# A change to a kernel

A Trainium2 kernel in raw Bass. Each change is traced through the code before it is run; then its result is given, and at the end why.

## The inputs

From the reference program:

~~~python
kernel_name = 'mk_xattn_ffn_d1_seqx_r2_d04c1f'
~~~

The reference program's inputs, by name, type and shape:

~~~text
x: float32 [8, 512, 512]
ctx_1024: float32 [8, 77, 512]
mask_BxSxS2_bk1: bool [8, 512, 77]
L0_xattn_W_merge: float32 [512, 512]
L0_xattn_b_merge: float32 [512]
L0_ffn_sim_matrix: float32 [512, 16]
L0_ffn_gates: float32 [16]
L0_ffn_q_proj: float32 [16, 512, 64]
L0_ffn_k_proj: float32 [16, 512, 64]
L0_ffn_v_proj: float32 [16, 512, 64]
L0_ffn_o_proj: float32 [16, 64, 512]
~~~

## The kernel

This version passes the check below. Parts that the changes do not touch are left out, as marked.

~~~python
from contextlib import ExitStack
import concourse.bass as bass
from concourse import mybir
ALU = mybir.AluOpType
ACT = mybir.ActivationFunctionType
AX = mybir.AxisListType
F32 = mybir.dt.float32
F32R = mybir.dt.float32r
U8 = mybir.dt.uint8
P = 128
NEG_INF = -1.0e9
CAUSAL_FILL = -1.0e30
LN_EPS = 1e-5
NORM_FLOOR = 1e-12
HEAD_SCALE = 0.125
# ... lines 16 to 23 left out
PROJECT_AT = {13: (0, 0), 15: (0, 1), 17: (1, 0), 18: (1, 1), 21: (2, 0), 23: (2, 1), 25: (3, 0), 26: (3, 1)}
STATS_SLOT, NORM_SLOT, H_T_SLOT, LOGITS_SLOT = 0, 1, 3, 4
LOGITS_T_SLOT = 5
class Seq:
    def __init__(self):
        self.base, self.k, self.static = 0, 0, 0
    def step(self):
        self.k += 1
        return self.base + self.k
# ... lines 33 to 40 left out
    def leave(self, per, turns):
        assert self.k == per, (self.k, per)
        self.base = self.static = self.first + per * turns
        self.k = 0
def products(a, b):
    return ((a[0], b[0]), (a[0], b[1]), (a[1], b[0]))
def cross_attention_then_experts_kernel(nc, x, ctx_in, mask, merge_t, bias, sim, gates, w_qkv, w_o, out):
    B, S, D = x.shape
    C = ctx_in.shape[1]
    E = sim.shape[1]
    DH = w_qkv.shape[2] // E // 3
    TILES = S // P
    KC = D // P
    Q3 = 3 * DH
    PAIRS = E // 2
    SLOTS = TILES * PAIRS
    OC = E * DH // P
    HALF = OC // 2
    CP = C + 1
    CE = CP + CP % 2
    assert TILES == 4 and KC == 4 and PAIRS == 8 and DH == 64 and SLOTS == 32 and B == 8
    W_COLS = w_qkv.shape[1] * w_qkv.shape[2]
    W_PIECE = W_COLS // B
    REV_TOP = float(E)
    x2_dram = nc.dram_tensor("x2_scratch", (B, S, D), F32, kind="Internal").ap()
    whole = ExitStack()
    with whole:
# ... lines 68 to 72 left out
            def sem(name):
                return stack.enter_context(nc.semaphore(name))
# ... lines 75 to 77 left out
        sb, _, sem, pair = alloc(whole)
        Wqkv = pair("Wqkv", [P, W_COLS])
        simn = pair("simn", [P, KC, E])
        ident = sb("ident", [P, P])
        ident_r = sb("ident_r", [P, P], F32R)
        causal_r = sb("causal_r", [P, P], F32R)
        rev = sb("rev", [P, E])
        neg_sig = sb("neg_sig", [P, E])
        neg_half = sb("neg_half", [P, TILES])
        const_ready = sem("const_ready")
        first = ExitStack()
        with first:
            sb, ps, sem, pair = alloc(first)
            X = [sb(f"X{p}", [P, TILES, D]) for p in range(2)]
            XR = [sb(f"XR{p}", [P, TILES, D]) for p in range(2)]
            CTX = [sb(f"CTX{p}", [C, D]) for p in range(2)]
            ctx = [pair(f"ctx{p}", [CP, D]) for p in range(2)]
            MASK = [sb(f"MASK{p}", [P, TILES, C], U8) for p in range(2)]
            ctx_centred = sb("ctx_centred", [C, D])
            ctxT = pair("ctxT", [P, KC, CE])
            xT = [pair(f"xT{p}", [P, S]) for p in range(2)]
            scoresT = sb("scoresT", [CE, S])
            keep = sb("keep", [P, TILES, C])
            fill = sb("fill", [P, TILES, C])
            scores = sb("scores", [P, TILES, C])
            E_un = sb("E_un", [P, TILES, C])
            att_f = sb("att_f", [P, TILES, CE])
            att = pair("att", [P, TILES, CE])
            G = pair("G", [CP, D])
            mergeT = pair("mergeT", [P, KC, D])
            stage = sb("stage", [P, W_PIECE])
            sim_f = sb("sim_f", [P, KC, E])
            sim_sq = sb("sim_sq", [P, KC, E])
            sim_ss = sb("sim_ss", [P, E])
            sim_rn = sb("sim_rn", [P, E])
            half_e = sb("half_e", [P, E])
            ones_f = sb("ones_f", [P, P])
            gate_e = sb("gate_e", [P, E])
            bias_f = sb("bias_f", [1, D])
            bias_p = pair("bias_p", [1, D])
            causal_f = sb("causal_f", [P, P])
# ... lines 119 to 122 left out
            ctx_mean = sb("ctx_mean", [C, 2])
            neg_max = sb("neg_max", [P, TILES])
            row_sum = sb("row_sum", [P, TILES])
# ... lines 126 to 128 left out
            psST = ps("psST")
            psS = ps("psS")
            psG = ps("psG")
            psX2 = [ps(f"psX2{p}") for p in range(2)]
            psCT_v = psCT[:, 0:KC * CE].rearrange("p (c k) -> p c k", c=KC)
            psS_v = psS[:, 0:TILES * CE].rearrange("p (t k) -> p t k", t=TILES)
            ld_x = [sem(f"ld_x{p}") for p in range(2)]
            ld_ctx = [sem(f"ld_ctx{p}") for p in range(2)]
            ld_mask = [sem(f"ld_mask{p}") for p in range(2)]
            ld_w = sem("ld_w")
            ld_merge = sem("ld_merge")
            ld_sim = sem("ld_sim")
            ld_gates = sem("ld_gates")
            ld_bias = sem("ld_bias")
            st_x2 = [sem(f"st_x2{p}") for p in range(2)]
            bias_placed = sem("bias_placed")
            pool_init = sem("pool_init")
            dve_init = sem("dve_init")
            act_init = sem("act_init")
            sim_normed = sem("sim_normed")
            sim_summed = sem("sim_summed")
            merge_hi = sem("merge_hi")
            merge_lo = sem("merge_lo")
            w_hi = sem("w_hi")
            w_lo = sem("w_lo")
# ... lines 154 to 159 stand in the diff
            xT_moved = sem("xT_moved")
            xT_hi = sem("xT_hi")
            xT_lo = sem("xT_lo")
            xT_used = sem("xT_used")
            scoresT_out = sem("scoresT_out")
            scores_moved = sem("scores_moved")
            scores_read = sem("scores_read")
            mask_ready = sem("mask_ready")
            var_ready = sem("var_ready")
            scale_ready = sem("scale_ready")
            max_ready = sem("max_ready")
            exp_done = sem("exp_done")
            inv_ready = sem("inv_ready")
            att_scaled = sem("att_scaled")
            att_hi = sem("att_hi")
            att_lo = sem("att_lo")
            G_summed = sem("G_summed")
            G_hi = sem("G_hi")
            G_lo = sem("G_lo")
            resid_kept = sem("resid_kept")
            x2_summed = sem("x2_summed")
# ... lines 181 to 200 stand in the diff
                @block.sync
                def _(sp):
                    def tiles_of(dram, i):
                        return dram[bass.ds(i, 1)].rearrange("b (t p) d -> p (b t) d", p=P)
                    sp.dma_start(CTX[0][:], ctx_in[0]).then_inc(ld_ctx[0], 16)
                    sp.dma_start(X[0][:], tiles_of(x, 0)).then_inc(ld_x[0], 16)
                    sp.dma_start(sim_f[:], sim.rearrange("(c p) e -> p c e", p=P)).then_inc(ld_sim, 16)
                    sp.dma_start(MASK[0][:], tiles_of(mask, 0)).then_inc(ld_mask[0], 16)
                    sp.dma_start(gate_e[:], gates.partition_broadcast(P)).then_inc(ld_gates, 16)
                    sp.dma_start(bias_f[:], bias).then_inc(ld_bias, 16)
                    sp.dma_start(CTX[1][:], ctx_in[1]).then_inc(ld_ctx[1], 16)
                    sp.dma_start(X[1][:], tiles_of(x, 1)).then_inc(ld_x[1], 16)
                    sp.dma_start(MASK[1][:], tiles_of(mask, 1)).then_inc(ld_mask[1], 16)
# ... lines 214 to 246 stand in the diff
                @block.gpsimd
                def _(pool):
                    pool.memset(neg_half[:], -0.5).then_inc(pool_init, 1)
                    pool.memset(half_e[:], -0.5).then_inc(pool_init, 1)
                    pool.memset(ones_f[:], 1.0).then_inc(pool_init, 1)
                    pool.wait_ge(pool_init, 3)
                    pool.affine_select(out=ident[:], in_=ones_f[:], compare_op=ALU.is_equal, fill=0.0, base=0,
                                       pattern=[[-1, P]], channel_multiplier=1).then_inc(pool_init, 1)
                    pool.memset(causal_f[:], 0.0).then_inc(pool_init, 1)
                    pool.wait_ge(pool_init, 5)
                    pool.affine_select(out=causal_f[:], in_=causal_f[:], compare_op=ALU.is_ge, fill=CAUSAL_FILL,
                                       base=0, pattern=[[-1, P]], channel_multiplier=1).then_inc(pool_init, 1)
                    pool.iota(rev[:], pattern=[[-1, E]], base=E, channel_multiplier=0,
                              allow_small_or_imprecise_dtypes=True).then_inc(pool_init, 1)
                    def power(m, p):
                        pool.wait_ge(var_ready, m + 1)
                        pool.tensor_tensor(row_scale[p][:], var_in[:], neg_half[:], ALU.pow).then_inc(scale_ready, 1)
# ... lines 264 to 302 stand in the diff
                            act.wait_ge(xT_used, KC * i + c - 1)
                        act.activation(xT[c % 2][0][:], psXT[c % 2][:], ACT.Copy).then_inc(xT_hi, 1)
                    def split_ahead(m):
                        act.wait_ge(ctxT_moved, m + 1)
                        if from_batch(m, 1):
                            act.wait_ge(xT_used, KC * m)
# ... lines 309 to 315 stand in the diff
                                act.activation(E_un[:, t, :], scores[:, t, :], ACT.Exp, bias=neg_max[:, t:t + 1],
                                               accum_out=row_sum[:, t:t + 1]).then_inc(exp_done, 1)
                        if score:
                            split_x(i, 2)
                        if back:
                            act.wait_ge(inv_ready, i)
                            if from_batch(i, 2):
                                act.wait_ge(att_lo, i - 1)
                                act.wait_ge(G_summed, i - 1)
                            for t in range(TILES):
                                last = act.activation(att_f[:, t, 0:C], E_un[:, t, :], ACT.Copy,
                                                      scale=row_inv[:, t:t + 1])
                            last.then_inc(att_scaled, 1)
                            act.wait_ge(att_scaled, i)
# ... lines 330 to 367 stand in the diff
                    own = Seq()
                    def link(ins):
                        ins.then_inc(dve_own, 1)
# ... lines 371 to 384 stand in the diff
                        dve.drain()
                        for t in range(TILES):
                            last = dve.bn_aggr(mv[:, t, :], stats[:, t, :])
                        link(last)
                        if from_batch(m, 1):
                            dve.wait_ge(scale_ready, m)
                        dve.tensor_scalar(var_in[:], mv[:, :, 1], LN_EPS, float(D), ALU.add, ALU.mult
                                          ).then_inc(var_ready, 1)
                    def split_x(i, c):
                        dve.wait_ge(xT_hi, KC * i + c + 1)
                        lo(xT[c % 2][1][:], psXT[c % 2][:], xT[c % 2][0][:], xT_lo)
                    def split_ahead(m):
                        dve.wait_ge(ctxT_hi, m + 1)
                        lo(ctxT[1][:, :, 0:C], psCT_v[:, :, 0:C], ctxT[0][:, :, 0:C], ctxT_lo)
                        split_x(m, 0)
                        split_x(m, 1)
                    def mask_scores(i, p):
                        dve.wait_ge(scores_moved, i + 1)
                        dve.wait_ge(scale_ready, i + 1)
                        dve.wait_ge(mask_ready, i + 1)
                        if from_batch(i, 1):
                            dve.wait_ge(exp_done, TILES * i)
                        for t in range(TILES):
                            last = dve.scalar_tensor_tensor(
                                out=scores[:, t, :], in0=psS_v[:, t, 0:C], scalar=row_scale[p][:, t:t + 1],
                                in1=keep[:, t, :], op0=ALU.mult, op1=ALU.mult)
                        last.then_inc(scores_read, 1)
# ... lines 412 to 433 stand in the diff
                        if score:
# ... lines 435 to 470 stand in the diff
                        pe.wait_ge(centred, m + 1)
                        if from_batch(m, 1):
                            pe.wait_ge(ctxT_lo, m)
                        for c in range(KC):
                            last = pe.transpose(psCT_v[:, c, 0:C], ctx_centred[:, c * P:(c + 1) * P],
                                                ident[0:C, 0:C])
                        last.then_inc(ctxT_moved, 1)
                    def move_x(m, p, c):
                        if c == 0:
                            pe.wait_ge(ld_x[p], 16 * turns(m, p))
                        if from_batch(m, 1) or c >= 2:
                            pe.wait_ge(xT_lo, KC * m + c - 1)
                        for t in range(TILES):
                            last = pe.transpose(psXT[c % 2][:, t * P:(t + 1) * P], X[p][:, t, c * P:(c + 1) * P],
                                                ident[:])
                        last.then_inc(xT_moved, 1)
                    def sum_scores(i, c):
                        pe.wait_ge(xT_lo, KC * i + c + 1)
                        if c == 0:
# ... lines 490 to 511 stand in the diff
                            pe.wait_ge(att_lo, i)
# ... lines 513 to 520 stand in the diff
                                                     start=(t == 0 and n == 0), stop=(t == TILES - 1 and n == 2))
                            last.then_inc(G_summed, 1)
                        if score:
                            pe.wait_ge(scoresT_out, i + 1)
                            if from_batch(i, 1):
                                pe.wait_ge(scores_read, i)
                            for t in range(TILES):
                                last = pe.transpose(psS_v[:, t, 0:C], scoresT[0:C, t * P:(t + 1) * P],
# ... lines 529 to 554 stand in the diff
def experts_block(nc, whole, alloc, x2_dram, w_o, out, Wqkv, simn, ident, ident_r, causal_r, rev, neg_sig,
                  neg_half, const_ready, sizes):
    B, S, D, E, DH, TILES, KC, Q3, PAIRS, SLOTS, OC, HALF = sizes
    N_TILES = B * TILES
    PW = 2 * Q3
    GK = 32 + E
    sb, ps, sem, pair = alloc(whole)
    Wo = pair("Wo", [P, OC, D])
    X2 = sb("X2", [P, D])
    H = sb("H", [P, D])
    hT = [pair(f"hT{p}", [P, D]) for p in range(2)]
# ... lines 566 to 577 left out
    resid = [sb(f"resid{p}", [P, D]) for p in range(2)]
    RW = [sb(f"RW{p}", [P, E]) for p in range(2)]
    RW_all = sb("RW_all", [P, N_TILES * E])
# ... lines 581 to 589 left out
    logit = sb("logit", [P, E])
    rank = sb("rank", [P, E])
    pick1 = sb("pick1", [P, E])
    picks = sb("picks", [P, E])
    other = sb("other", [P, E])
    active = sb("active", [P, E])
# ... lines 596 to 633 left out
    LOOP = B - 3
    def bodies(eng, body, seqs):
# ... lines 636 to 643 left out
        body(B - 1, True, True, False)
        body(B, False, True, False)
    def job_lists(k, b, qkv, attn, last_prep):
        j, g = divmod(k, PAIRS)
        prepare = qkv and (last_prep or j < TILES - 1)
        return j, g, prepare
# ... lines 650 to 660 left out
    with nc.Block() as block:
        @block.sync
        def _(sp):
            sp.dma_start(X2[:], x2_dram[0, 0:P, :]).then_inc(x2_in, 16)
# ... lines 665 to 668 left out
            def row(dram, b, t):
                return dram.rearrange("b (t p) d -> (b t) p d", p=P)[bass.ds(TILES * b + t, 1)].rearrange(
# ... lines 671 to 674 left out
            def load_resid(b, i):
                if not isinstance(b, int) or TILES * (b - 1) + i >= 2:
                    sp.wait_ge(y_out[i % 2], 16 * (2 * (b - 1) + i // 2))
                sp.dma_start(resid[i % 2][:], row(x2_dram, b - 1, i)).then_inc(res_in[i % 2], 16)
            def body(b, qkv, attn, prep):
                for j in range(TILES):
                    if qkv and (prep or j < TILES - 1):
                        sp.wait_ge(h_ready, TILES * b + j + 1)
                        sp.dma_start(X2[:], row(x2_dram, b, j + 1)).then_inc(x2_in, 16)
# ... lines 684 to 701 left out
        def _(pool):
            def powers(t, p):
                pool.wait_ge(pow_asked, t + 1)
                pool.tensor_tensor(pow_out[p][:], pow_in[:], neg_half[:, 0:2], ALU.pow).then_inc(pow_done, 1)
            def keep_gates(t, p):
                pool.wait_ge(rw_ready, t + 1)
                pool.tensor_copy(RW_all[:, bass.ds(t * E, E)], RW[p][:]).then_inc(rw_kept, 1)
# ... lines 709 to 716 left out
            for sign, base in (None, None), (1, 0), (-1, DH - 1):
                for p in range(2):
                    for row in (0, 32):
                        rows = probs[p][row:row + E, :].rearrange("k (c m) -> k c m", m=P)
# ... lines 721 to 733 left out
            def body(b, qkv, attn, prep):
                for k in range(SLOTS):
                    j, g, prepare = job_lists(k, b, qkv, attn, prep)
# ... lines 737 to 739 left out
                    if not attn and k % WO_EVERY == 0:
                        n = k // WO_EVERY
                        pool.wait_ge(wo_hi, n + 1)
                        pool.tensor_tensor(Wo[1][:, n, :], mixed_f[n % 2][:].rearrange("p a l -> p (a l)"),
                                           Wo[0][:, n, :].bitcast(F32), ALU.subtract).then_inc(wo_lo, 1)
                    if attn and k in GATES_AT:
# ... lines 746 to 752 left out
                        pool.tensor_tensor(twice, rw, inv, ALU.mult).then_inc(gates_divided, 1)
                    if attn and k in MIX_AT:
# ... lines 755 to 757 left out
                        pool.tensor_tensor(mixedT[1][:, pair_of, :], mixed_f[u % 2][:],
                                           mixedT[0][:, pair_of, :].bitcast(F32), ALU.subtract).then_inc(mix_lo, 1)
# ... lines 760 to 763 left out
        def _(act):
            moves = Seq()
            def copy_h(t, p):
                if not isinstance(t, int) or t >= 2:
                    act.wait_ge(qkv_summed, PAIRS * (t - 1))
                act.wait_ge(moved, moves.step())
                act.activation(hT[p][0][:], psT[moves.bank()][:], ACT.Copy).then_inc(moved_hi, 1)
            def gate(t):
                act.wait_ge(gate_in_ready, t + 1)
                act.activation(gate_exp[:], gate_in[:], ACT.Exp).then_inc(gate_exp_ready, 1)
            def copy_logits():
                act.wait_ge(moved, moves.step())
                act.activation(logitT[0:E, :], psT[moves.bank()][0:E, 0:P], ACT.Copy).then_inc(moved_hi, 1)
# ... lines 777 to 780 left out
            def body(b, qkv, attn, prep):
                for k in range(SLOTS):
                    j, g, prepare = job_lists(k, b, qkv, attn, prep)
# ... lines 784 to 791 left out
                    if attn and k in PROBS_T_AT:
# ... lines 793 to 797 left out
                        act.activation(keys_of(probsT[i // 2][0], i),
                                       psT[moves.bank()][:, 0:(i + 1) * P].rearrange("p (s l) -> p s l", l=P),
                                       ACT.Copy).then_inc(moved_hi, 1)
                    i = tile_copies(k, qkv, attn)
                    if i is not None:
# ... lines 803 to 809 left out
                        act.activation(qkT[0][:, :, i * P:(i + 1) * P], src, ACT.Copy).then_inc(moved_hi, 1)
                        act.activation(V[0][:, i, :, :], v_twice(i), ACT.Copy).then_inc(v_hi, 1)
# ... lines 812 to 817 left out
                    if attn and k in MIX_AT:
                        h, u = MIX_AT[k]
                        act.wait_ge(moved_lo, moves.step())
# ... lines 821 to 824 left out
                        act.activation(mixedT[0][:, 2 * u:2 * u + 2, :], mixed_f[u % 2][:], ACT.Copy).then_inc(mix_hi, 1)
                    if prepare and g == LOGITS_SLOT:
                        copy_logits()
                    if attn and k in SCORES_AT:
# ... lines 829 to 832 left out
                        act.activation(probs[i % 2][:, 0:(i + 1) * P], psM[:, 0:(i + 1) * P], ACT.Exp,
                                       bias=neg_mx[i % 2][:, 1:2], scale=HEAD_SCALE,
                                       accum_out=p_sum[i % 2][:]).then_inc(exp_done, 1)
                    if attn and k in VALUES_AT:
                        h = VALUES_AT[k]
                        act.wait_ge(valued, 2 * (b - 1) + h + 1)
                        act.activation(attT[h][:], psM[:, 0:2 * P], ACT.Copy).then_inc(attT_out, 1)
# ... lines 840 to 843 left out
        def _(dve):
            own, moves, his = Seq(), Seq(), Seq()
            def link(ins):
                ins.then_inc(own2, 1)
                dve.wait_ge(own2, own.step())
            def lo(dst, cols, dst_hi, view=None):
                moves.step()
                bank = psT[moves.bank()]
                src = bank[:, cols] if view is None else view(bank)
                dve.wait_ge(moved_hi, his.step())
                dve.tensor_tensor(dst, src, dst_hi.bitcast(F32), ALU.subtract).then_inc(moved_lo, 1)
            def row_stats(t):
                dve.wait_ge(x2_in, 16 * (t + 1))
                dve.bn_stats(stats[:], X2[:])
                dve.drain()
                link(dve.bn_aggr(mv[:], stats[:]))
                link(dve.tensor_scalar(pow_tmp[:, 0:1], mv[:, 1:2], LN_EPS, None, ALU.add))
                link(dve.reciprocal(pow_tmp[:, 1:2], pow_tmp[:, 0:1]))
                link(dve.scalar_tensor_tensor(out=pow_tmp[:, 1:2], in0=mv[:, 1:2], scalar=float(D),
                                              in1=pow_tmp[:, 1:2], op0=ALU.mult, op1=ALU.mult))
                dve.tensor_copy(pow_in[:, 0:1], pow_tmp[:, 0:1])
                dve.tensor_scalar(pow_in[:, 1:2], pow_tmp[:, 1:2], NORM_FLOOR ** 2, None, ALU.max
                                  ).then_inc(pow_asked, 1)
# ... lines 867 to 913 left out
            def body(b, qkv, attn, prep):
                for k in range(SLOTS):
                    j, g, prepare = job_lists(k, b, qkv, attn, prep)
# ... lines 917 to 999 left out
        def _(pe):
# ... lines 1001 to 1028 left out
            def body(b, qkv, attn, prep):
# ... lines 1030 to 1032 left out
                for k in range(SLOTS):
                    j, g, prepare = job_lists(k, b, qkv, attn, prep)
# ... lines 1035 to 1123 left out
                    if attn and k in PROJECT_AT:
                        i, part = PROJECT_AT[k]
# ... lines 1126 to 1138 left out
def kernel(x, ctx_1024, mask_BxSxS2_bk1, L0_xattn_W_merge, L0_xattn_b_merge, L0_ffn_sim_matrix, L0_ffn_gates,
# ... lines 1140 to 1144 left out
    E, D, DH = L0_ffn_q_proj.shape
# ... lines 1146 to 1172 left out
~~~

## The check

Each version is built for the chip and then run in the instruction-level simulator with its race detector on. The run must end, and the outputs must be finite and agree with the reference within bounds. A version can fail by a data race, a semaphore race, a deadlock, NaN or inf, wrong values, a read of memory that it has not written, or a refusal by the build. The simulator fills memory that was never written with NaN and refuses most reads of bytes that still belong to an earlier tile.

## Change 1, to the kernel above

~~~diff
--- before.py
+++ after.py
@@ -154,6 +154,7 @@
             ctx_hi = sem("ctx_hi")
             ctx_lo = sem("ctx_lo")
             centred = sem("centred")
+            ctx_summed = sem("ctx_summed")
             ctxT_moved = sem("ctxT_moved")
             ctxT_hi = sem("ctxT_hi")
             ctxT_lo = sem("ctxT_lo")
@@ -181,20 +182,22 @@
             x2_added = sem("x2_added")
             dve_own = sem("dve_own")
             def steps(eng, step, own=None, per=0):
-                step(0, 0, True, True, False)
-                step(1, 1, True, True, True)
+                step(0, 0, True, True, False, False)
+                step(1, 1, True, True, True, False)
                 with eng.Fori(0, (B - 4) // 2) as n:
                     if own:
                         own.enter(n, per)
                     for p in range(2):
-                        step(2 * n + 2 + p, p, True, True, True)
+                        step(2 * n + 2 + p, p, True, True, True, True)
                     if own:
                         own.leave(per, (B - 4) // 2)
-                step(B - 2, 0, True, True, True)
-                step(B - 1, 1, True, False, True)
-                step(B, 0, False, False, True)
+                step(B - 2, 0, True, True, True, True)
+                step(B - 1, 1, True, False, True, True)
+                step(B, 0, False, False, True, True)
+                step(B + 1, 1, False, False, False, True)
             def turns(i, p):
                 return i // 2 + 1 if isinstance(i, int) else (i - p) // 2 + 1
+            FREE = 2
             def from_batch(i, least):
                 return not isinstance(i, int) or i >= least
             with nc.Block() as block:
@@ -214,33 +217,32 @@
                     sp.dma_start(XR[1][:].rearrange("p t d -> p (t d)"), merge_t).then_inc(ld_merge, 16)
                     sp.wait_ge(act_init, 1)
                     sp.dma_start(G[0][C:CP, :].bitcast(F32), bias_p[0][:].bitcast(F32)).then_inc(bias_placed, 16)
-                    sp.wait_ge(dve_init, 1)
+                    sp.wait_ge(dve_init, 2)
                     sp.dma_start(G[1][C:CP, :].bitcast(F32), bias_p[1][:].bitcast(F32)).then_inc(bias_placed, 16)
                     w_flat = w_qkv.rearrange("p c n -> p (c n)")
-                    def step(i, p, score, ahead, back):
-                        j = i - 1
+                    def step(i, p, score, ahead, back, tail):
                         if score:
                             if from_batch(i, 1):
                                 sp.wait_ge(w_hi, i)
                                 sp.wait_ge(w_lo, i)
                             sp.dma_start(stage[:], w_flat[:, bass.ds(i * W_PIECE, W_PIECE)]).then_inc(ld_w, 16)
+                        if tail:
+                            for h in range(2):
+                                sp.wait_ge(x2_added, FREE + TILES * (i - 2) + 2 * h + 2)
+                                dst = x2_dram.rearrange("b (h t p) d -> (b h) p t d", p=P, h=2)
+                                sp.dma_start(dst[bass.ds(2 * (i - 2) + h, 1)].rearrange("a p t d -> p (a t) d"),
+                                             XR[p][:, 2 * h:2 * h + 2, :]).then_inc(st_x2[p], 16)
                         if ahead and not (isinstance(i, int) and i + 2 >= B):
-                            sp.wait_ge(centred, i + 1)
-                            sp.wait_ge(ctx_lo, i + 1)
-                            sp.dma_start(CTX[p][:], ctx_in[bass.ds(i + 2, 1)].rearrange("b c d -> (b c) d")
-                                         ).then_inc(ld_ctx[p], 16)
                             sp.wait_ge(xT_moved, KC * (i + 1))
                             sp.wait_ge(resid_kept, i + 1)
                             sp.wait_ge(var_ready, i + 1)
+                            sp.wait_ge(mask_ready, i + 1)
+                            sp.wait_ge(centred, i + 1)
+                            sp.wait_ge(ctx_lo, i + 1)
                             sp.dma_start(X[p][:], tiles_of(x, i + 2)).then_inc(ld_x[p], 16)
-                            sp.wait_ge(mask_ready, i + 1)
                             sp.dma_start(MASK[p][:], tiles_of(mask, i + 2)).then_inc(ld_mask[p], 16)
-                        if back:
-                            for h in range(2):
-                                sp.wait_ge(x2_added, TILES * j + 2 * h + 2)
-                                dst = x2_dram.rearrange("b (h t p) d -> (b h) p t d", p=P, h=2)
-                                sp.dma_start(dst[bass.ds(2 * j + h, 1)].rearrange("a p t d -> p (a t) d"),
-                                             XR[1 - p][:, 2 * h:2 * h + 2, :]).then_inc(st_x2[1 - p], 16)
+                            sp.dma_start(CTX[p][:], ctx_in[bass.ds(i + 2, 1)].rearrange("b c d -> (b c) d")
+                                         ).then_inc(ld_ctx[p], 16)
                     steps(sp, step)
                     for p in range(2):
                         sp.wait_ge(st_x2[p], 16 * B)
@@ -264,39 +266,32 @@
                     def masks(i, p):
                         pool.tensor_scalar(keep[:], MASK[p][:], -1.0, 1.0, ALU.mult, ALU.add)
                         pool.tensor_scalar(fill[:], MASK[p][:], NEG_INF, None, ALU.mult).then_inc(mask_ready, 1)
-                    def step(i, p, score, ahead, back):
+                    def step(i, p, score, ahead, back, tail):
+                        if score:
+                            pool.wait_ge(ld_mask[p], 16 * turns(i, p))
                         if back:
                             pool.wait_ge(att_hi, i)
                             pool.tensor_tensor(att[1][:], att_f[:], att[0][:].bitcast(F32), ALU.subtract
                                                ).then_inc(att_lo, 1)
                         if score:
-                            pool.wait_ge(ld_mask[p], 16 * turns(i, p))
-                            pool.wait_ge(ctx_hi, i + 1)
-                            if from_batch(i, 1):
-                                pool.wait_ge(max_ready, i)
-                            pool.tensor_tensor(ctx[p][1][0:C, :], CTX[p][:], ctx[p][0][0:C, :].bitcast(F32),
-                                               ALU.subtract).then_inc(ctx_lo, 1)
                             masks(i, p)
-                        if ahead:
-                            power(i + 1, 1 - p)
-                        if score:
                             pool.wait_ge(w_hi, i + 1)
                             dst = bass.ds(i * W_PIECE, W_PIECE)
                             pool.tensor_tensor(Wqkv[1][:, dst], stage[:], Wqkv[0][:, dst].bitcast(F32),
                                                ALU.subtract).then_inc(w_lo, 1)
+                        if ahead:
+                            power(i + 1, 1 - p)
+                        if score:
+                            pool.wait_ge(ctx_hi, i + 1)
+                            pool.tensor_tensor(ctx[p][1][0:C, :], CTX[p][:], ctx[p][0][0:C, :].bitcast(F32),
+                                               ALU.subtract).then_inc(ctx_lo, 1)
+                        if isinstance(i, int) and i == 0:
+                            pool.wait_ge(sim_summed, 2)
+                            pool.tensor_tensor(sim_rn[:], sim_ss[:], half_e[:], ALU.pow).then_inc(sim_normed, 1)
                     power(0, 0)
-                    pool.wait_ge(sim_summed, 2)
-                    pool.tensor_tensor(sim_rn[:], sim_ss[:], half_e[:], ALU.pow).then_inc(sim_normed, 1)
                     steps(pool, step)
                 @block.scalar
                 def _(act):
-                    act.wait_ge(ld_bias, 16)
-                    act.activation(bias_p[0][:], bias_f[:], ACT.Copy).then_inc(act_init, 1)
-                    act.wait_ge(ld_gates, 16)
-                    act.activation(gate_e[:], gate_e[:], ACT.Exp, scale=-1.0).then_inc(act_init, 1)
-                    act.wait_ge(pool_init, 6)
-                    act.activation(ident_r[:], ident[:], ACT.Copy).then_inc(const_ready, 1)
-                    act.activation(causal_r[:], causal_f[:], ACT.Copy).then_inc(const_ready, 1)
                     def split_x(i, c):
                         act.wait_ge(xT_moved, KC * i + c + 1)
                         if from_batch(i, 1) or c >= 2:
@@ -309,7 +304,16 @@
                         act.activation(ctxT[0][:, :, 0:C], psCT_v[:, :, 0:C], ACT.Copy).then_inc(ctxT_hi, 1)
                         split_x(m, 0)
                         split_x(m, 1)
-                    def step(i, p, score, ahead, back):
+                    def centre(m, p):
+                        act.wait_ge(ld_ctx[p], 16 * turns(m, p))
+                        if from_batch(m, 1):
+                            act.wait_ge(ctxT_moved, m)
+                        act.activation(ctx_centred[:], CTX[p][:], ACT.Copy, scale=-1.0 / D, accum_out=ctx_mean[:, 0:1]
+                                       ).then_inc(ctx_summed, 1)
+                        act.wait_ge(ctx_summed, m + 1)
+                        act.activation(ctx_centred[:], CTX[p][:], ACT.Identity, bias=ctx_mean[:, 0:1]
+                                       ).then_inc(centred, 1)
+                    def step(i, p, score, ahead, back, tail):
                         if back:
                             act.wait_ge(max_ready, i)
                             for t in range(TILES):
@@ -330,38 +334,50 @@
                             act.activation(att[0][:], att_f[:], ACT.Copy).then_inc(att_hi, 1)
                         if score:
                             split_x(i, 3)
-                            act.wait_ge(ld_ctx[p], 16 * turns(i, p))
-                            if from_batch(i, 2):
-                                act.wait_ge(x2_summed, TILES * (i - 1))
-                            else:
-                                act.wait_ge(dve_init, 2)
-                            act.activation(ctx[p][0][0:C, :], CTX[p][:], ACT.Copy).then_inc(ctx_hi, 1)
+                        if ahead:
+                            centre(i + 1, 1 - p)
+                        if score:
                             act.wait_ge(xT_used, KC * (i + 1))
                             if from_batch(i, 1):
                                 act.wait_ge(scores_moved, i)
                             act.activation(scoresT[:], psST[0:CE, :], ACT.Copy).then_inc(scoresT_out, 1)
+                            act.wait_ge(ld_w, 16 * (i + 1))
+                            dst = bass.ds(i * W_PIECE, W_PIECE)
+                            act.activation(Wqkv[0][:, dst], stage[:], ACT.Copy).then_inc(w_hi, 1)
+                        if back:
+                            act.wait_ge(G_summed, i)
+                            if from_batch(i, 2):
+                                act.wait_ge(x2_summed, TILES * (i - 1))
+                            act.activation(G[0][0:C, :], psG[0:C, :], ACT.Copy).then_inc(G_hi, 1)
+                        if score:
+                            if from_batch(i, 2):
+                                act.wait_ge(x2_summed, TILES * (i - 1))
+                            else:
+                                act.wait_ge(dve_init, 1)
+                            act.activation(ctx[p][0][0:C, :], CTX[p][:], ACT.Copy).then_inc(ctx_hi, 1)
+                        if isinstance(i, int) and i == 0:
+                            act.wait_ge(ld_merge, 16)
+                            act.activation(mergeT[0][:], XR[1][:], ACT.Copy).then_inc(merge_hi, 1)
+                        if ahead:
+                            split_ahead(i + 1)
+                        if score:
                             if from_batch(i, 2):
                                 act.wait_ge(st_x2[p], 32 * (turns(i, p) - 1))
                             elif i == 1:
                                 act.wait_ge(merge_lo, 1)
                             act.activation(XR[p][:], X[p][:], ACT.Copy).then_inc(resid_kept, 1)
-                        if back:
-                            act.wait_ge(G_summed, i)
-                            if from_batch(i, 2):
-                                act.wait_ge(x2_summed, TILES * (i - 1))
-                            act.activation(G[0][0:C, :], psG[0:C, :], ACT.Copy).then_inc(G_hi, 1)
-                        if isinstance(i, int) and i == 0:
-                            act.wait_ge(ld_merge, 16)
-                            act.activation(mergeT[0][:], XR[1][:], ACT.Copy).then_inc(merge_hi, 1)
+                        if isinstance(i, int) and i == 1:
                             act.wait_ge(sim_normed, 2)
                             act.activation(simn[0][:], sim_f[:], ACT.Copy).then_inc(sim_normed, 1)
-                        if ahead:
-                            split_ahead(i + 1)
-                        if score:
-                            act.wait_ge(ld_w, 16 * (i + 1))
-                            dst = bass.ds(i * W_PIECE, W_PIECE)
-                            act.activation(Wqkv[0][:, dst], stage[:], ACT.Copy).then_inc(w_hi, 1)
+                    centre(0, 0)
                     split_ahead(0)
+                    act.wait_ge(ld_bias, 16)
+                    act.activation(bias_p[0][:], bias_f[:], ACT.Copy).then_inc(act_init, 1)
+                    act.wait_ge(ld_gates, 16)
+                    act.activation(gate_e[:], gate_e[:], ACT.Exp, scale=-1.0).then_inc(act_init, 1)
+                    act.wait_ge(pool_init, 6)
+                    act.activation(ident_r[:], ident[:], ACT.Copy).then_inc(const_ready, 1)
+                    act.activation(causal_r[:], causal_f[:], ACT.Copy).then_inc(const_ready, 1)
                     steps(act, step)
                 @block.vector
                 def _(dve):
@@ -371,14 +387,7 @@
                         dve.wait_ge(dve_own, own.step())
                     def lo(dst, src, hi, signal):
                         dve.tensor_tensor(dst, src, hi.bitcast(F32), ALU.subtract).then_inc(signal, 1)
-                    def prepare(m, p):
-                        dve.wait_ge(ld_ctx[p], 16 * turns(m, p))
-                        link(dve.tensor_reduce(ctx_mean[:, 0:1], CTX[p][:], AX.X, ALU.add))
-                        link(dve.tensor_scalar(ctx_mean[:, 1:2], ctx_mean[:, 0:1], -1.0 / D, None, ALU.mult))
-                        if from_batch(m, 1):
-                            dve.wait_ge(ctxT_moved, m)
-                        dve.tensor_scalar(ctx_centred[:], CTX[p][:], ctx_mean[:, 1:2], None, ALU.add
-                                          ).then_inc(centred, 1)
+                    def row_stats(m, p):
                         dve.wait_ge(ld_x[p], 16 * turns(m, p))
                         for t in range(TILES):
                             dve.bn_stats(stats[:, t, :], X[p][:, t, :])
@@ -412,22 +421,36 @@
                         dve.wait_ge(scores_read, i + 1)
                         link(dve.tensor_tensor(scores[:], scores[:], fill[:], ALU.add))
                         dve.tensor_reduce(neg_max[:], scores[:], AX.X, ALU.max, negate=True).then_inc(max_ready, 1)
-                    def step(i, p, score, ahead, back):
-                        q = 1 - p
-                        j = i - 1
+                    def add_residual(i, p, t):
+                        dve.wait_ge(x2_summed, TILES * (i - 2) + t + 1)
+                        dve.wait_ge(resid_kept, i - 1)
+                        dve.tensor_tensor(XR[p][:, t, :], psX2[t % 2][:], XR[p][:, t, :], ALU.add
+                                          ).then_inc(x2_added, 1)
+                    def step(i, p, score, ahead, back, tail):
                         if back:
                             dve.wait_ge(exp_done, TILES * i)
                             dve.reciprocal(row_inv[:], row_sum[:]).then_inc(inv_ready, 1)
                         if score:
                             split_x(i, 2)
+                        if tail:
+                            add_residual(i, p, 0)
+                        if score:
                             split_x(i, 3)
+                        if tail:
+                            for t in range(1, 3):
+                                add_residual(i, p, t)
                         if isinstance(i, int) and i == 0:
+                            dve.wait_ge(ld_sim, 16)
+                            dve.tensor_tensor(sim_sq[:], sim_f[:], sim_f[:], ALU.mult).then_inc(dve_init, 1)
+                            dve.wait_ge(sim_summed, 1)
+                            dve.tensor_scalar(sim_ss[:], psG[:, 0:E], NORM_FLOOR ** 2, None, ALU.max
+                                              ).then_inc(sim_summed, 1)
                             dve.wait_ge(merge_hi, 1)
                             lo(mergeT[1][:], XR[1][:], mergeT[0][:], merge_lo)
-                            dve.wait_ge(sim_normed, 3)
-                            lo(simn[1][:], sim_f[:], simn[0][:], const_ready)
                         if ahead:
-                            prepare(i + 1, q)
+                            row_stats(i + 1, 1 - p)
+                        if tail:
+                            add_residual(i, p, 3)
                         if back:
                             dve.wait_ge(G_hi, i)
                             lo(G[1][0:C, :], psG[0:C, :], G[0][0:C, :], G_lo)
@@ -435,36 +458,28 @@
                             mask_scores(i, p)
                         if ahead:
                             split_ahead(i + 1)
-                        if back:
-                            dve.wait_ge(resid_kept, i)
-                            for t in range(TILES):
-                                dve.wait_ge(x2_summed, TILES * j + t + 1)
-                                dve.tensor_tensor(XR[q][:, t, :], psX2[t % 2][:], XR[q][:, t, :], ALU.add
-                                                  ).then_inc(x2_added, 1)
-                    dve.wait_ge(act_init, 1)
-                    lo(bias_p[1][:], bias_f[:], bias_p[0][:], dve_init)
+                        if isinstance(i, int) and i == 1:
+                            link(dve.tensor_scalar(gate_e[:], gate_e[:], 1.0, None, ALU.add))
+                            link(dve.reciprocal(gate_e[:], gate_e[:]))
+                            dve.tensor_scalar(neg_sig[:], gate_e[:], -1.0, None, ALU.mult).then_inc(const_ready, 1)
+                            dve.wait_ge(sim_normed, 1)
+                            for c in range(KC):
+                                last = dve.tensor_tensor(sim_f[:, c, :], sim_f[:, c, :], sim_rn[:], ALU.mult)
+                            last.then_inc(sim_normed, 1)
+                            dve.wait_ge(sim_normed, 3)
+                            lo(simn[1][:], sim_f[:], simn[0][:], const_ready)
+                    for part in range(2):
+                        dve.memset(ctxT[part][:].bitcast(F32), 0.0)
                     for p in range(2):
                         dve.memset(ctx[p][0][:].bitcast(F32), 1.0)
                         dve.memset(ctx[p][1][:].bitcast(F32), 0.0)
-                    dve.memset(att_f[:], 0.0)
-                    for part in range(2):
-                        last = dve.memset(ctxT[part][:].bitcast(F32), 0.0)
-                    last.then_inc(dve_init, 1)
-                    prepare(0, 0)
+                    dve.memset(att_f[:], 0.0).then_inc(dve_init, 1)
+                    dve.memset(row_sum[:], 1.0).then_inc(x2_added, FREE)
+                    split_ahead(0)
+                    row_stats(0, 0)
                     dve.wait_ge(act_init, 2)
-                    link(dve.tensor_scalar(gate_e[:], gate_e[:], 1.0, None, ALU.add))
-                    link(dve.reciprocal(gate_e[:], gate_e[:]))
-                    dve.tensor_scalar(neg_sig[:], gate_e[:], -1.0, None, ALU.mult).then_inc(const_ready, 1)
-                    dve.wait_ge(ld_sim, 16)
-                    dve.tensor_tensor(sim_sq[:], sim_f[:], sim_f[:], ALU.mult).then_inc(dve_init, 1)
-                    dve.wait_ge(sim_summed, 1)
-                    dve.tensor_scalar(sim_ss[:], psST[:, 0:E], NORM_FLOOR ** 2, None, ALU.max).then_inc(sim_summed, 1)
-                    dve.wait_ge(sim_normed, 1)
-                    for c in range(KC):
-                        last = dve.tensor_tensor(sim_f[:, c, :], sim_f[:, c, :], sim_rn[:], ALU.mult)
-                    last.then_inc(sim_normed, 1)
-                    split_ahead(0)
-                    steps(dve, step, own, 2 * 4)
+                    lo(bias_p[1][:], bias_f[:], bias_p[0][:], dve_init)
+                    steps(dve, step, own, 2 * 2)
                 @block.tensor
                 def _(pe):
                     def move_ctx(m):
@@ -490,22 +505,43 @@
                             pe.wait_ge(ctxT_lo, i + 1)
                             if from_batch(i, 1):
                                 pe.wait_ge(scoresT_out, i)
-                            else:
-                                pe.wait_ge(sim_summed, 2)
                         for n, (a, b) in enumerate(products(ctxT, xT[c % 2])):
                             last = pe.matmul(psST[0:CE, :], a[:, c, :], b[:],
                                              start=(c == 0 and n == 0), stop=(c == KC - 1 and n == 2))
                         last.then_inc(xT_used, 1)
-                    def step(i, p, score, ahead, back):
-                        q = 1 - p
-                        j = i - 1
+                    def sum_x2(i, p, t):
+                        if t == 0:
+                            pe.wait_ge(G_lo, i - 1)
+                            pe.wait_ge(ctx_lo, i - 1)
+                        pe.wait_ge(x2_added, FREE + TILES * (i - 2) + t - 1)
+                        for k, (a, b) in enumerate(products(ctx[p], G)):
+                            last = pe.matmul(psX2[t % 2][:], a[:, t * P:(t + 1) * P], b[:], start=(k == 0), stop=(k == 2))
+                        last.then_inc(x2_summed, 1)
+                    def step(i, p, score, ahead, back, tail):
                         if score:
                             sum_scores(i, 0)
                             move_x(i, p, 2)
+                        if tail:
+                            sum_x2(i, p, 0)
+                        if score:
                             sum_scores(i, 1)
                             move_x(i, p, 3)
+                        if tail:
+                            sum_x2(i, p, 1)
+                        if score:
                             sum_scores(i, 2)
+                        if tail:
+                            sum_x2(i, p, 2)
+                        if score:
                             sum_scores(i, 3)
+                        if tail:
+                            sum_x2(i, p, 3)
+                        if isinstance(i, int) and i == 0:
+                            pe.wait_ge(dve_init, 3)
+                            for c in range(KC):
+                                last = pe.matmul(psG[:, 0:E], ones_f[:], sim_sq[:, c, :], start=(c == 0),
+                                                 stop=(c == KC - 1))
+                            last.then_inc(sim_summed, 1)
                         if ahead:
                             move_ctx(i + 1)
                         if back:
@@ -513,8 +549,9 @@
                             if isinstance(i, int) and i == 1:
                                 pe.wait_ge(merge_lo, 1)
                                 pe.wait_ge(bias_placed, 32)
+                                pe.wait_ge(sim_summed, 2)
                             else:
-                                pe.wait_ge(G_lo, j)
+                                pe.wait_ge(G_lo, i - 1)
                             for t in range(TILES):
                                 for n, (a, b) in enumerate(products(att, mergeT)):
                                     last = pe.matmul(psG[0:CE, :], a[:, t, :], b[:, t, :],
@@ -529,26 +566,12 @@
                                                     ident[0:C, 0:C])
                             last.then_inc(scores_moved, 1)
                         if ahead:
-                            move_x(i + 1, q, 0)
-                            move_x(i + 1, q, 1)
-                        if back:
-                            pe.wait_ge(G_lo, i)
-                            pe.wait_ge(ctx_lo, i)
-                            for t in range(TILES):
-                                if from_batch(j, 1) or t >= 2:
-                                    pe.wait_ge(x2_added, TILES * j + t - 1)
-                                for k, (a, b) in enumerate(products(ctx[q], G)):
-                                    last = pe.matmul(psX2[t % 2][:], a[:, t * P:(t + 1) * P], b[:],
-                                                     start=(k == 0), stop=(k == 2))
-                                last.then_inc(x2_summed, 1)
+                            move_x(i + 1, 1 - p, 0)
+                            move_x(i + 1, 1 - p, 1)
                     pe.wait_ge(pool_init, 4)
                     move_ctx(0)
                     move_x(0, 0, 0)
                     move_x(0, 0, 1)
-                    pe.wait_ge(dve_init, 3)
-                    for c in range(KC):
-                        last = pe.matmul(psST[:, 0:E], ones_f[:], sim_sq[:, c, :], start=(c == 0), stop=(c == KC - 1))
-                    last.then_inc(sim_summed, 1)
                     steps(pe, step)
         experts_block(nc, whole, alloc, x2_dram, w_o, out, Wqkv, simn, ident, ident_r, causal_r, rev, neg_sig,
                       neg_half, const_ready, (B, S, D, E, DH, TILES, KC, Q3, PAIRS, SLOTS, OC, HALF))
~~~

### Trace

1. Hunks in order.
 - Semaphores: `ctx_summed` added.
 - `steps`: a sixth argument `tail`, a step `B + 1`, and `FREE = 2`.
 - SP: `dve_init` target 1 to 2; x2 stores of batch i-2 under `tail`; CTX load moved after X and MASK.
 - Pool: masks, `w_lo`, `power`, `ctx_lo` reordered; `sim_rn` moved into step 0.
 - ACT: initial copies moved behind `split_ahead(0)`; new `centre` writes `ctx_centred` and `ctx_mean`; step reordered.
 - DVE: `prepare` becomes `row_stats`; `add_residual` one step later; memsets reordered; `row_sum` memset gives `x2_added` 2; `own` per 8 to 4; the sim sum is read from psG.
 - PE: `sum_x2` one step later, interleaved with scores; sim sum moved to psG in step 0.

2. `steps`. B is 8, so the calls are 0, 1, a loop over 2..5, then 6, 7, 8, 9. `tail` runs for i = 2..9 and serves batch i-2 = 0..7. Parity of i-2 equals p, so XR[p] and ctx[p] are the right buffers. Step 9 passes p = 1 for batch 7. The counts cover every batch once.

3. `x2_added`. The memset gives 2, then 32 adds give 34 in all. Can `sum_x2` overwrite a psX2 bank still being read? At i = 2, t = 0 and 1 wait for 1 and 2, met by FREE alone; t = 2 waits for 3, meaning tile 0 has been added. At i = 3, t = 0 waits for 5, so batch 0 tile 2 is added. SP at i = 9, h = 1 waits for 2+28+4 = 34. Each bank is free when rewritten.

4. `own`. The removed `prepare` had two links; bn_aggr and the fill add keep one each. That is 2 per step and 4 per loop turn, equal to `2 * 2`. The two gate links sit at literal i = 1, outside the loop. The assert in `leave` holds.

5. Residual and store. `add_residual` waits for `resid_kept` i-1, which is batch i-2. ACT rewrites XR[p] only after `st_x2[p]` reaches 32*(turns-1); at i = 2 that is 32, batch 0's two stores. At i = 1 it waits for `merge_lo` before overwriting the merge data in XR[1]. Ordered.

6. ctx and G reuse. ACT's write of ctx[p][0] at i = 2 waits for `x2_summed` 4, so batch 0's products have finished; Pool's ctx[p][1] follows `ctx_hi`. G[0] and then G[1] follow the same count. For i = 0 and 1 the write of ctx follows `dve_init` 1, given by the att_f memset, issued after the ctx memsets on one FIFO engine.

7. Removed wait on `max_ready` in Pool before `masks`. Can keep and fill be overwritten while DVE reads them? For i of 1 or more Pool first waits for `att_hi` i, and ACT gives that only after `act.wait_ge(max_ready, i)`. The transitive order closes it.

8. Possible cycle in a middle step, i = 4. PE's `sum_scores(4,2)` needs DVE split 2, which precedes add 0; `sum_x2(4,0,2)` needs add 0, which needs `sum_x2(4,0,0)`, issued earlier, and `resid_kept` 3 from ACT step 2. ACT's G copy needs G_summed 4; PE reaches it after `move_ctx(5)`, which needs `centred` 6, given by `centre(5)` earlier in ACT's step. Pool's power(5) needs DVE `row_stats(5)`, whose X came from SP's step 3. SP's store in step 4 needs add 3, with nothing from SP's later loads in step 4. No cycle appears.

9. Step 0 sim work. PE waits for `dve_init` 3: att_f, bias_p, sim_sq give 1, 2, 3, all on DVE. psG is written, DVE reads it after `sim_summed` 1 and gives 2; PE waits for 2 at i = 1 before G. `sim_normed` goes 1 by Pool, 2 by DVE, 3 by ACT, each waiting for the one before. Sound.

10. `centre` as arithmetic. The Copy scaled by -1/D sums to minus the mean in `ctx_mean[:, 0:1]`; the code waits for `ctx_summed`, then Identity adds it as a bias. ACTIVATE takes a scale, a per-partition bias and an accumulator output, so the operands are legal. For m of 1 or more it waits for `ctxT_moved` m before overwriting `ctx_centred`. The values agree with the old centring.

11. What went with the removed `prepare(0, 0)`? Formerly DVE ran its memsets, among them `dve.memset(ctxT[part][:].bitcast(F32), 0.0)`, and only afterwards gave `centred`. PE waited for `centred`, gave `ctxT_moved`, and ACT's write of ctxT[0] came after that. So DVE's memset was ordered before ACT's write through `centred`. Now ACT itself gives `centred`.

12. Is there another edge? ACT's new prologue is `centre(0, 0)` then `split_ahead(0)`. `centre` waits for `ld_ctx[0]` 16, given by SP's first DMA, issued with no wait on DVE, and for its own `ctx_summed` 1. `split_ahead(0)` waits for `ctxT_moved` 1; `from_batch(0, 1)` is false. Then it runs `act.activation(ctxT[0][:, :, 0:C], psCT_v[:, :, 0:C], ACT.Copy)`. PE before that waits for `pool_init` 4 and `centred` 1, neither from DVE. ACT's first `dve_init` wait is in step 0, after this write.

13. Hence columns 0..C-1 of ctxT[0] have two writers, DVE's memset and ACT's copy, with no chain between them. Putting the ctxT memsets first on DVE makes them likely to finish during the CTX DMA, which has about 2 µs of fixed cost, but that is timing only; the Trainium skill's overview states that engines run in parallel and synchronize only through semaphores.

14. Other first writes by ACT: att_f and row_sum follow `max_ready`, a later DVE signal than their memsets. Closed.

15. Weighing: counts, buffers and progress hold up. The fault found is the write-after-write on ctxT[0] in the prologue, unordered in every run; with typical timing the values would be right, so the expected failure is the race detector's report there, before any output is compared.

Verdict before the run: it fails with a data race (chance of passing: 7 in 100).

### Result

The version failed with a data race.

~~~text
RaceCondition: Single-core race (core 0)
WRITE(ctxT_hi) without proper synchronization with prior op WRITE(ctxT_hi) which is DVE instruction #1, but this WRITE is only synchronized with DVE instructions through #0.
Prior Instruction I-710 : DVE Memset out=[dt.float32@ctxT_hi_set:[[312, 128], [1, 312]]] mode=Const constant=0 
Current Instruction I-354 : ACT Activation wait:S[ctxT_moved]>=1 out=[dt.float32r@ctxT_hi_set:[[312, 128], [78, 4], [1, 77]]] in=[dt.float32@psCT_set:[[512, 128], [78, 4], [1, 77]], 0, 1, 0] func=ActivationFunctionType.Copy  update:S[ctxT_hi]++1
~~~

## Trying a fix

Steps 11 to 13 found this: DVE memset I-710 and ACT copy I-354 both write ctxT_hi, and I-354 waits only for `ctxT_moved` 1. ACT needs `dve_init` 1 before its prologue `split_ahead(0)`; `att_f`'s memset gives it after both ctxT memsets.

~~~diff
--- before.py
+++ after.py
@@ -371,4 +371,5 @@
                             act.activation(simn[0][:], sim_f[:], ACT.Copy).then_inc(sim_normed, 1)
                     centre(0, 0)
+                    act.wait_ge(dve_init, 1)
                     split_ahead(0)
                     act.wait_ge(ld_bias, 16)
~~~

DVE reaches the `att_f` memset without any wait, so no cycle arises, and its increment follows the ctxT memsets. The increments to 2 and 3 follow `act_init` 2, which ACT gives after the new wait, so neither races with it. No count or allocation changes. The remaining risk is a second fault in the reordered steps that the early stop hid; the chains at printed lines appear closed. Chance of passing: 86 in 100.

The patched version passed the check.

The run confirms that the added wait clears the race and that no second fault stops the simulator; the patched version was not run on a chip. The patch cures the fault. It gives up the overlap of ACT's first `ctxT` copies with DVE's memsets, those of `ctx` and `att_f` included. Clearing only columns `C:CE` of both `ctxT[0]` and `ctxT[1]` would be another place to mend, untried here.

## Why change 1 failed

The checker's message shows the rule: two engines' writes to the same bytes need a semaphore chain. Before the change DVE gave `centred` itself, behind its memsets. The added wait rests on DVE's order, which the Trainium skill's TensorE page calls strict FIFO.

The Trainium skill's overview calls unsynchronized access a real hazard. On a chip a late memset could zero the high half of `ctxT`; the early memset makes that unlikely (not run).

The trace in hindsight. The forecast before the first run was right. Steps 11 and 12 decided it, and both hold. Recounted: `x2_added` ends at 2 + 32 = 34, `own` is two links a loop step and four a turn, and `dve_init` reaches 3. The patched version, which adds one wait, also settles the doubts of steps 3 to 10 as far as the simulator goes.

To carry over. When a signal such as `centred` moves to another engine, list every earlier read and write of the old engine that the signal had ordered, initial memsets included, and find what orders each one now.
